# A change to a kernel

A Trainium2 kernel in raw Bass. Each change is traced through the code before it is run; then its result is given, and at the end why.

## The inputs

From the reference program:

~~~python
kernel_name = 'mk_hybrid_d1_jaxref_r8_6f90a3'
~~~

The reference program's inputs, by name, type and shape:

~~~text
L0_attn_a_x: float32 [4, 1024, 128]
L0_attn_a_w_attn: float32 [256, 128]
L0_attn_a_b_attn: float32 [256]
L0_attn_a_w_k2: float32 [128, 128]
L0_attn_a_b_k2: float32 [128]
L0_attn_a_w_proj: float32 [128, 128]
L0_attn_a_b_proj: float32 [128]
L0_attn_b_W_in: float32 [128, 512]
L0_attn_b_conv_w: float32 [256, 1, 4]
L0_attn_b_conv_b: float32 [256]
L0_attn_b_W_x: float32 [256, 96]
L0_attn_b_W_dt: float32 [64, 256]
L0_attn_b_b_dt: float32 [256]
L0_attn_b_A_log: float32 [256, 16]
L0_attn_b_D: float32 [256]
L0_attn_b_W_out: float32 [256, 128]
L0_ffn_sw1: float32 [128, 256]
L0_ffn_sw2: float32 [128, 256]
L0_ffn_sw3: float32 [256, 128]
L0_ffn_ew1: float32 [8, 128, 256]
L0_ffn_ew2: float32 [8, 128, 256]
L0_ffn_ew3: float32 [8, 256, 128]
L0_ffn_rw: float32 [128, 8]
L0_ffn_rb: float32 [8]
~~~

## The kernel

This version passes the check below. Parts that the changes do not touch are left out, as marked.

~~~python
from contextlib import ExitStack
import concourse.bass as bass
from concourse import mybir
ALU = mybir.AluOpType
ACT = mybir.ActivationFunctionType
AX = mybir.AxisListType
F32 = mybir.dt.float32
BF16 = mybir.dt.bfloat16
I32 = mybir.dt.int32
P = 128
B, T, D = 4, 1024, 128
N = B * T
HEADS, HD = 16, 8
GH = 4
GPB = HEADS // GH
GROUPS = B * GPB
BLK = T // P
PARTS = 3
# ... lines 19 to 24 left out
UNIT = 512
# ... lines 26 to 28 left out
class Mem:
# ... lines 30 to 32 left out
    def sb(self, name, shape, dt=F32):
        return self.ctx.enter_context(self.nc.sbuf_tensor(f"{self.stage}_{name}", shape, dt))
    def ps(self, name, shape, dt=F32):
        return self.ctx.enter_context(self.nc.psum_tensor(f"{self.stage}_{name}", shape, dt))
    def sem(self, name):
        self.sems.append(self.held.enter_context(self.nc.semaphore(f"{self.stage}_{name}")))
        return self.sems[-1]
# ... lines 40 to 56 left out
    def pair(self, name):
        return [self.sem(f"{name}{k}") for k in range(2)]
class Turns:
    def __init__(self, eng, name, strides, room=4, first=0):
        self.eng = eng
        self.kept = {s: eng.alloc_register(f"{name}_turn_x{s}") for s in strides}
        self.scratch = [eng.alloc_register(f"{name}_value{n}") for n in range(room)]
# ... lines 64 to 93 left out
def constants(nc, m, dram):
    c = {}
    c["ident"] = m.sb("ident", [P, P])
    c["identb"] = m.sb("identb", [P, P], BF16)
# ... lines 98 to 101 left out
    filled, made, zero_stored = m.sem("filled"), m.sem("made"), m.sem("zero_stored")
# ... lines 103 to 128 left out
def project(nc, dram, c, a):
    with ExitStack() as ctx:
# ... lines 131 to 142 left out
        rstd = [m.sb(f"rstd{k}", [P, UPT]) for k in range(2)]
# ... lines 144 to 148 left out
        parts = [m.sb(f"parts{k}", [P, 2, PARTS, UNIT], BF16) for k in range(2)]
# ... lines 150 to 154 left out
        veps_ready, passed = m.pair("veps"), m.sem("passed")
# ... lines 156 to 259 left out
                    turned = nc.tensor.transpose(psw[:, j * P:(j + 1) * P], wrow[:, j, :], c["ident"][:])
# ... lines 261 to 272 left out
                            turned = nc.tensor.transpose(psx[k][:, j * P:(j + 1) * P], xn[k][:, j, :], c["ident"][:])
# ... lines 274 to 353 left out
    ch, j = UNITS[u]
    at = max(j * P, ch * QW)
# ... lines 356 to 391 left out
def spread(numbers, steps):
    cost = slot_costs()
    slots = [(s, p) for s in steps for p in range(3)]
    total, at, out = sum(cost[q] for q in slots), 0, {}
    for q in slots:
        at += cost[q]
        done = sum(len(v) for v in out.values())
# ... lines 399 to 432 left out
    before = sum(kept(p, q) for p in range(g) for q in range(RPP))
# ... lines 434 to 462 left out
def attention(nc, dram, c, early, a):
    with ExitStack() as ctx:
# ... lines 465 to 482 left out
        filled, passed, ones_ready, ones_stored = (m.sem(n) for n in ("filled", "passed", "ones_ready", "ones_st"))
# ... lines 484 to 491 left out
        split = [dram["parts"][q * PARTS:(q + 1) * PARTS].rearrange("s b (g d h) t -> (b g) s d (h t)", g=GPB, h=GH) for q in range(2)]
# ... lines 493 to 522 left out
            nc.tensor.transpose(turned_max(bank), nparts[:].rearrange("p s n -> p (s n)"), c["identb"][:]).then_inc(rows_done, 1)
# ... lines 524 to 529 left out
                done = nc.tensor.transpose(ps_rows[bank][:, b * P:(b + 1) * P], o[ch][:, b * P:(b + 1) * P], c["ident"][:])
# ... lines 531 to 664 left out
        def widen(pool, g, k, loads):
            pool.wait_ge(v_loaded[k % 2], loads * 16)
            if g >= 2:
                pool.wait_ge(pv_done, (g - 1) * UPG)
            pool.sem_inc(passed, 1)
            nc.gpsimd.tensor_copy(vw[k % 2][:, :, :, 0:HD + 1].rearrange("p j h n -> p (j h) n"),
                                  vc[k % 2][:].rearrange("p j (h n) -> p (j h) n", h=GH)).then_inc(v_wide, 1)
# ... lines 672 to 762 left out
def memory(nc, dram, c, early, a):
    with ExitStack() as ctx:
# ... lines 765 to 790 left out
        state_done, state_ready, a_done, a_ready, y_done = (m.sem(n) for n in ("state_done", "state_ready", "a_done", "a_ready", "y_done"))
        raw_ready, last_ready = m.sem("raw_ready"), m.sem("last_ready")
        ys_ready, p_done, xb_ready, x1_ready, passed, passed_sp = (m.sem(n) for n in ("ys_ready", "p_done", "xb_ready", "x1_ready", "passed", "passed_sp"))
# ... lines 794 to 836 left out
            nc.tensor.matmul(out, yt[k][:, b, :], c["ident"][:], start=True, stop=False, skip_group_check=True)
# ... lines 838 to 862 left out
                done = nc.tensor.transpose(ps_p[:, b, :], kaT[half // 2 % 2][:, at:at + P], c["ident"][:])
# ... lines 864 to 907 left out
        with nc.Block() as block:
# ... lines 909 to 916 left out
                nc.tensor.transpose(ps_p[:, 0, :], wrow[:], c["ident"][:]).then_inc(w_turned, 1)
# ... lines 918 to 985 left out
            def _(pool):
                def widen(i):
                    k = i % 2
                    pool.wait_ge(e_ready, i + 1)
                    if i >= 2:
                        pool.wait_ge(y_done, (i - 1) * BLK)
                    pool.sem_inc(passed, 1)
                    for r in range(GH):
                        nc.gpsimd.tensor_copy(ew[k][:].rearrange("p j (g h) n -> p j g h n", h=GH)[:, :, :, r, r * HD:(r + 1) * HD],
                                              e[k][:].rearrange("p j (g h d) -> p j g h d", g=GPB, h=GH)[:, :, :, r, :]).then_inc(ew_ready, 1)
# ... lines 996 to 1026 left out
TILES_IN = N // P
# ... lines 1028 to 1042 left out
DEEP = 8
# ... lines 1044 to 1061 left out
def route(nc, dram, c, a, stage, src, w, w_loaded, count, t):
    with ExitStack() as ctx:
# ... lines 1064 to 1066 left out
        ones, before = m.sb("ones", [P, P], BF16), m.sb("before", [P, P], BF16)
        x = [m.sb(f"x{k}", [P, UPT, D]) for k in range(DEEP)]
        stats, mv = m.sb("stats", [P, UPT, 6]), m.sb("mv", [P, TILES_IN, 2])
        rstd, veps, power = (m.sb(n, [P, TILES_IN]) for n in ("rstd", "veps", "power"))
# ... lines 1071 to 1093 left out
        x_loaded, stored = [m.sem(f"x_ld{k}") for k in range(DEEP)], m.pair("stored")
# ... lines 1095 to 1100 left out
        made, step_dve, tabled, passed = m.sem("made"), m.sem("step_dve"), m.sem("tabled"), m.sem("passed")
# ... lines 1102 to 1185 left out
                done = nc.tensor.transpose(ps_x[:, j * P:(j + 1) * P], xn[u % DEEP][:, 0, j, 0:D], c["ident"][:])
# ... lines 1187 to 1219 left out
        def twin_act(act, u):
            k = u % DEEP
            act.wait_ge(xn_ready, u * UPT + UPT)
            nc.scalar.activation(xn[k][:, 1, :, 0:D], xn[k][:, 0, :, 0:D], ACT.Copy).then_inc(twin_ready, 1)
# ... lines 1224 to 1231 left out
        def pads(eng, sem, experts):
# ... lines 1233 to 1236 left out
        with nc.Block() as block:
            @block.sync
            def _(sp):
# ... lines 1240 to 1255 left out
                for u in range(UNITS_IN):
                    sp.wait_ge(base_ready, u + 1)
                    sp.dma_start(unit_of(dram["base"], u), base[u % 2][:]).then_inc(stored[u % 2], 16)
# ... lines 1259 to 1263 left out
                for k in range(2):
                    sp.wait_ge(stored[k], UNITS_IN // 2 * 16)
# ... lines 1266 to 1284 left out
            def _(dve):
                dve.wait_ge(ready, 5)
                nc.vector.tensor_copy(before[:], c["strict"][:, 0, :]).then_inc(set_up, 1)
                for free in (region, count):
                    nc.vector.tensor_scalar(free[:], number[:, 0, :], float(REGION), None, ALU.mult).then_inc(set_up, 1)
# ... lines 1290 to 1297 left out
                for s in range(UNITS_IN + 2):
# ... lines 1299 to 1301 left out
                    if s == UNITS_IN:
                        dve.wait_ge(count_ready, UNITS_IN)
                        nc.vector.tensor_tensor(count[:], count[:], region[:], ALU.subtract).then_inc(count_ready, 1)
                        dve.wait_ge(count_ready, UNITS_IN + 1)
                        nc.vector.tensor_copy(counti[:], count[0:1, :]).then_inc(counted, 1)
                    if s == UNITS_IN + 1:
                        dve.wait_ge(made, 4)
# ... lines 1309 to 1339 left out
            def _(pool):
# ... lines 1341 to 1346 left out
                def rstd_of(g):
                    at = group_of(GROUP_ENDS[g] - 1)
                    pool.wait_ge(veps_ready, g + 1)
                    pool.sem_inc(passed, 1)
                    nc.gpsimd.tensor_tensor(rstd[:, at], veps[:, at], power[:, at], ALU.pow).then_inc(rstd_ready, 1)
# ... lines 1352 to 1355 left out
                nc.gpsimd.iota(t["tile"][:], pattern=[[1, TILES_EX], [0, EXPERTS]], base=0, channel_multiplier=0,
                               allow_small_or_imprecise_dtypes=True).then_inc(made, 1)
                nc.gpsimd.iota(t["enum"][:], pattern=[[0, TILES_EX], [1, EXPERTS]], base=0, channel_multiplier=0,
                               allow_small_or_imprecise_dtypes=True).then_inc(made, 1)
                nc.gpsimd.memset(t["onesv"][:], 1.0).then_inc(made, 1)
                nc.gpsimd.iota(t["idle"][:], pattern=[[ROWS, TILES_EX]], base=IDLE - FULL * ROWS, channel_multiplier=0,
                               allow_small_or_imprecise_dtypes=True).then_inc(made, 1)
                rstd_of(1)
                for u in range(UNITS_IN):
# ... lines 1365 to 1370 left out
                    pool.sem_inc(passed, 1)
# ... lines 1372 to 1389 left out
def make_table(nc, dve, t, count, step_dve, tabled):
# ... lines 1391 to 1394 left out
    def did(done):
        nonlocal steps
        steps += 1
        done.then_inc(step_dve, 1)
        dve.wait_ge(step_dve, steps)
# ... lines 1400 to 1419 left out
def run_experts(nc, dram, c, stage, w, w_loaded, t, base, base_loaded):
    with ExitStack() as ctx:
# ... lines 1422 to 1432 left out
        step, passed = m.sem("step"), m.sem("passed")
# ... lines 1434 to 1453 left out
        with nc.Block() as block:
            @block.sync
            def _(sp):
# ... lines 1457 to 1459 left out
                def body(i, at, q, on):
                    if past(i, 1):
                        sp.wait_ge(sent[q], now(i * (SUB * 16)))
                        sp.sem_inc(step, 1)
# ... lines 1464 to 1467 left out
            def _(dve):
                dve.wait_ge(w_loaded, 4 * 16)
                turns = Turns(dve, stage + "_dve", EXPERT_STRIDES, first=1)
                def body(i, at, q, on):
# ... lines 1472 to 1477 left out
                    if on[1]:
# ... lines 1479 to 1483 left out
                        nc.vector.tensor_tensor(hid[z][:], act1[z][:], ps_h[1][z][:], ALU.mult).then_inc(hid_ready, 1)
                pipeline(body, turns, dve, [0, 1])
            @block.tensor
            def _(pe):
# ... lines 1488 to 1490 left out
                def body(i, at, q, on):
# ... lines 1492 to 1503 left out
                    if on[1]:
# ... lines 1505 to 1509 left out
                        for n, said in enumerate((h1_done, h2_done)):
                            for h in range(HC):
                                done = nc.tensor.matmul(ps_h[n][z][:, h, :], w12[z][:, n * HIDDEN + h * P:n * HIDDEN + (h + 1) * P], xT[z][:], start=True, stop=True)
                            done.then_inc(said, 1)
# ... lines 1514 to 1518 left out
                            done = nc.tensor.transpose(ps_x[q % 2][:, j * P:(j + 1) * P], x[q][:, j, 0:D], c["ident"][:])
# ... lines 1520 to 1522 left out
            def _(act):
                turns = Turns(act, stage + "_act", EXPERT_STRIDES, first=1)
                def body(i, at, q, on):
# ... lines 1526 to 1541 left out
                    if on[0]:
# ... lines 1543 to 1545 left out
                        nc.scalar.activation(xT[q % 2][:], ps_x[q % 2][:, 0:ROWS], ACT.Copy).then_inc(xT_ready, 1)
                pipeline(body, turns, act, [0, 1, 3])
            @block.gpsimd
            def _(pool):
                turns = Turns(pool, stage + "_pool", sorted(set(EXPERT_STRIDES + [SUB * AHEAD])), first=1)
                def body(i, at, q, on):
                    s = i * AHEAD + q
                    for j in range(SUB):
                        pool.wait_ge(out_ready, now(s * SUB + (j + 1)))
                        pool.sem_inc(passed, 1)
# ... lines 1556 to 1561 left out
def join(nc, dram, stage, dst, base, base_loaded):
    with ExitStack() as ctx:
# ... lines 1564 to 1569 left out
        both_ready, out_ready, stored = m.sem("both"), m.sem("out"), m.sem("stored")
# ... lines 1571 to 1574 left out
        with nc.Block() as block:
            @block.sync
            def _(sp):
                for u in range(units):
                    sp.dma_start(wide(y[0][:, u, :]), unit_of(dram["ey"], u)).then_inc(y_loaded[u], 16)
                for u in range(units):
                    sp.wait_ge(out_ready, u + 1)
                    sp.dma_start(unit_of(dst, u), wide(out[u][:])).then_inc(stored, 16)
                sp.wait_ge(stored, units * 16)
# ... lines 1584 to 1602 left out
        dram[name] = nc.dram_tensor(f"{name}_dram", shape, dt).ap()
# ... lines 1604 to 1606 left out
INNER, STATES, TAPS, DT_RANK = 256, 16, 4, 64
CH = INNER // P
CPI = P // STATES
SETS = 32 // CPI
QUADS = 4
PER_HALF = SETS * QUADS
PER_BATCH = CH * PER_HALF
# ... lines 1614 to 1621 stand in the diff
PE_AT = {0: [("conv0", 0)], 2: [("conv1", 0)], 3: [("out", 0)], 4: [("out", 1)], 6: [("z0", 0), ("z1", 0), ("turn", 1)],
         7: [("conv0", 1)], 8: [("conv1", 1)], 10: [("dr", 0)], 11: [("dt0", 0), ("dt1", 0)], 12: [("z0", 1), ("z1", 1)],
# ... lines 1624 to 1638 stand in the diff
        n = 2 * (phase - 1 if part in ("out", "residual", "store") else phase + 1) + k
        if part == "finish":
            n = phase - k
        if part in ("sum", "stats", "rstd") and n < OPENED:
            continue
        if 0 <= n < (B if part == "finish" else HALVES):
            out.append((part, n))
    return out
def bank_turns():
    out = list(PE_FIRST)
    for phase in range(B):
# ... lines 1650 to 1655 left out
def kept_by(part, n):
    at = turn_of(part, n)
    return sum((p == "out") == (part == "out") for p, _ in TURNS[:at + 1])
def scan(nc, dram, c, a, kept, dst):
    with ExitStack() as ctx:
        m = Mem(nc, ctx, "ssm")
        win, wconv = m.sb("win", [P, 2 * INNER]), m.sb("wconv", [P, TAPS, INNER])
        src = [dram["base"], dram["ey"][0:N, :], dram["ey"][N:TOP * N, :]]
        conv_b, dt_b, skip = m.sb("conv_b", [P, CH]), m.sb("dt_b", [P, CH]), m.sb("skip", [P, CH])
# ... lines 1665 to 1671 stand in the diff
        stats, mv = m.sb("stats", [P, UPT, 6]), [m.sb(f"mv{k}", [P, UPT, 2]) for k in range(2)]
        veps, power, scaled = (m.sb(n, [P, UPT]) for n in ("veps", "power", "scaled"))
        rstd, shift = [m.sb(f"rstd{k}", [P, UPT]) for k in range(2)], [m.sb(f"shift{k}", [P, UPT]) for k in range(2)]
# ... lines 1675 to 1682 stand in the diff
        delta = m.sb("delta", [P, CH, UNIT])
        wide = [m.sb(f"wide{s}", [P, T]) for s in range(WIDE_RING)]
        decay = [m.sb(f"decay{s}", [P, T]) for s in range(DECAY_RING)]
        h = [m.sb(f"h{s}", [P, T]) for s in range(H_RING)]
        hc = m.sb("hc", [P, HC_RING, T])
        taps = hc[:, 0, :].rearrange("p (o t) -> p o t", t=TAPS)
        alog, by_state = hc[0:PER_BATCH, 1, 0:P], hc[0:PER_BATCH, 2, 0:P]
        out = [m.sb(f"out{k}", [P, UPT, D]) for k in range(2)]
        ps_u = [m.ps(f"ps_u{s}", [P, T]) for s in range(2)]
        ps_y = m.ps("ps_y", [P, T])
        ps_m = [m.ps(f"ps_m{s}", [P, UNIT]) for s in range(2)]
        conv_loaded, w_loaded, w_ready, filled, made, passed, passed_sp = (m.sem(n) for n in ("conv_ld", "w_ld", "w_ready", "filled", "made", "passed", "passed_sp"))
        a_turned, a_ready = m.sem("a_turned"), m.sem("a_ready")
        x_loaded, x_kept, xr_loaded, out_stored = (m.pair(n) for n in ("x_ld", "x_kept", "xr_ld", "out_st"))
        half_summed, x_summed, stat, mean, veps_ready, rstd_ready, scaled_ready, shift_ready = (m.sem(n) for n in (
# ... lines 1698 to 1706 stand in the diff
        def dtx_of(n):
            return work[n % 2][:, 0:CH, :]
        def soft_of(n):
            return work[n % 2][:, CH:, :]
        def did(n, ch=CH - 1):
            return n + CH + 1 if n >= 2 else 2 * ch + n + 1
        def some(n, ch):
# ... lines 1714 to 1722 stand in the diff
            b, s = t // PER_BATCH, t % PER_BATCH
            return b, s // PER_HALF, s % PER_HALF // QUADS, s % QUADS
        def unit_of(t, n):
            return t[n * UNIT:(n + 1) * UNIT, :].rearrange("(j p) d -> p j d", p=P)
        def cols(n):
            return slice(n % 2 * UNIT, (n % 2 + 1) * UNIT)
# ... lines 1729 to 1736 left out
        def prepare_pe(part, n):
# ... lines 1738 to 1742 left out
                    done = nc.tensor.transpose(bank[:, j * P:(j + 1) * P], xn[:, j, :], c["ident"][:])
# ... lines 1744 to 1765 left out
            else:
                ch = int(part[-1])
                nc.tensor.wait_ge(bank_kept, kept_by("dr", n))
# ... lines 1769 to 1771 left out
        def prepare_act(act, part, n, ch=CH - 1):
            b, k, at = n // 2, n % 2, some(n, ch)
            if part == "norm":
# ... lines 1775 to 1777 left out
                if n >= 2:
                    act.wait_ge(bank_done, turn_of("dt1", n - 1 - k) + 1)
                for j in range(UPT):
                    nc.scalar.activation(xn[:, j, :], x[k][:, j, :], ACT.Identity, bias=shift[k][:, j:j + 1],
                                         scale=rstd[k][:, j:j + 1]).then_inc(xn_ready, 1)
                return
            if part == "silu":
                act.wait_ge(bank_kept, kept_by("z1", n))
                if b >= 2:
                    act.wait_ge(bank_done, turn_of("out", 2 * b - 3) + 1)
                    act.wait_ge(u_ready, did(2 * (b - 1) - 1))
                nc.scalar.activation(gated[b % 2][:, :, cols(n)], work[n % 2][:], ACT.Silu).then_inc(gated_ready, 1)
                return
            if part == "abs":
                act.wait_ge(bank_kept, kept_by(f"dt{ch}", n))
                nc.scalar.activation(soft_of(n)[:, at], dtx_of(n)[:, at], ACT.Abs).then_inc(abs_ready, 1)
                return
            if part == "exp":
                act.wait_ge(abs_ready, did(n) if n >= 2 else CH * n + ch + 1)
                nc.scalar.activation(soft_of(n)[:, at], soft_of(n)[:, at], ACT.Exp, scale=-1.0).then_inc(exp_ready, 1)
                return
            if part == "ln":
# ... lines 1800 to 1816 stand in the diff
                done = nc.scalar.activation(xnT[:, TAPS - 1 + k * UNIT:TAPS - 1 + (k + 1) * UNIT], bank[:], ACT.Copy)
# ... lines 1818 to 1824 stand in the diff
            elif part == "dr":
                done = nc.scalar.activation(dr, bank[0:DT_RANK, :], ACT.Copy)
            elif part == "b":
                if b >= 2:
                    act.wait_ge(dbx_done, (b - 1) * PER_BATCH)
                done = nc.scalar.activation(bb[b % 2][:, cols(n)], bank[:], ACT.Copy)
            elif part == "c":
                if b >= 2:
                    act.wait_ge(hc_done, (b - 1) * PER_BATCH)
                done = nc.scalar.activation(cb[b % 2][:, cols(n)], bank[:], ACT.Copy)
# ... lines 1835 to 1839 left out
        def prepare_dve(dve, part, n, ch=CH - 1):
            b, k, at = n // 2, n % 2, some(n, ch)
            if part == "stats":
# ... lines 1843 to 1848 left out
                dve.sem_inc(passed, 1)
                for j in range(UPT):
                    nc.vector.bn_aggr(mv[k][:, j, :], stats[:, j, :]).then_inc(mean, 1)
            else:
                dve.wait_ge(ln_ready, did(n, ch))
                if n >= 2:
                    dve.wait_ge(u_ready, did(n - 1))
                    dve.wait_ge(delta_stored[1 - k], ((n - 1) // 2 + 1) * 16)
                    dve.wait_ge(delta_begun[0], 16)
                nc.vector.scalar_tensor_tensor(delta_of(n)[:, at], dtx_of(n)[:, at], 0.0, soft_of(n)[:, at], ALU.max, ALU.add).then_inc(delta_ready, 1)
        def sum_x(eng, ops, n):
            b, k = n // 2, n % 2
            first, second = halves_of(n)
            eng.wait_ge(x_loaded[k], (b + 1) * 48)
            eng.sem_inc(passed, 1)
            ops.tensor_tensor(first[:], first[:], second[:], ALU.add).then_inc(half_summed, 1)
            eng.wait_ge(half_summed, n + 1)
            eng.sem_inc(passed, 1)
            ops.tensor_tensor(x[k][:], x[k][:], first[:], ALU.add).then_inc(x_summed, 1)
        def make_u(eng, ops, n, ch=CH - 1):
# ... lines 1869 to 1886 stand in the diff
            pool.wait_ge(shift_ready, n)
            if n >= 2:
                pool.wait_ge(xn_ready, (n - 1) * UPT)
            pool.sem_inc(passed, 1)
            nc.gpsimd.tensor_scalar(veps[:], mv[k][:, :, 1], EPS, 1.0, ALU.add, ALU.mult).then_inc(veps_ready, 1)
            pool.wait_ge(veps_ready, n + 1)
            pool.sem_inc(passed, 1)
            nc.gpsimd.tensor_tensor(rstd[k][:], veps[:], power[:], ALU.pow).then_inc(rstd_ready, 1)
            pool.wait_ge(rstd_ready, n + 1)
            pool.sem_inc(passed, 1)
            nc.gpsimd.tensor_tensor(scaled[:], mv[k][:, :, 0], rstd[k][:], ALU.mult).then_inc(scaled_ready, 1)
            pool.wait_ge(scaled_ready, n + 1)
            pool.sem_inc(passed, 1)
            nc.gpsimd.tensor_scalar(shift[k][:], scaled[:], -1.0, 1.0, ALU.mult, ALU.mult).then_inc(shift_ready, 1)
        def prepare_pool(pool, part, n):
            if part == "sum":
# ... lines 1903 to 1927 stand in the diff
            if j == 0:
                if group:
                    nc.tensor.wait_ge(yg_ready, group // SETS)
                for at in (0, UNIT):
                    nc.tensor.matmul(ps_y[:, at:at + UNIT], wskip[:, ch, :], gated[b % 2][:, ch, at:at + UNIT],
                                     start=True, stop=False, skip_group_check=True)
            nc.tensor.wait_ge(hc_done, (group + 1) * QUADS)
            for at in (0, UNIT):
                for q in range(QUADS):
                    done = nc.tensor.matmul(ps_y[32 * q:32 * q + 32, at:at + UNIT], gather[:, j, :],
                                            hc[:, (group * QUADS + q) % HC_RING, at:at + UNIT],
                                            start=False, stop=j == SETS - 1, skip_group_check=True)
# ... lines 1940 to 1949 left out
        def make_decay(act, t):
            b, ch, j, q = of_item(t)
            act.wait_ge(wide_loaded[t % WIDE_RING], (t // WIDE_RING + 1) * 16)
# ... lines 1953 to 1955 left out
            nc.scalar.activation(decay[t % DECAY_RING][:], wide[t % WIDE_RING][:], ACT.Exp, scale=aneg[:, at:at + 1]).then_inc(decay_ready, 1)
        def scan_item(dve, t):
# ... lines 1958 to 1960 left out
            dve.wait_ge(u_spread, t + 1)
            nc.vector.tensor_tensor(ps_u[t % 2][:], ps_u[t % 2][:], bb[b % 2][:], ALU.mult).then_inc(dbx_done, 1)
# ... lines 1963 to 1966 left out
            nc.vector.tensor_tensor_scan(h[t % H_RING][:], decay[t % DECAY_RING][:], ps_u[t % 2][:], 0.0,
                                         ALU.mult, ALU.add).then_inc(scan_done, 1)
        def weigh(pool, t):
            b = t // PER_BATCH
            if t % PER_BATCH == 0:
# ... lines 1972 to 1980 stand in the diff
            pool.wait_ge(scan_done, t + 1)
            pool.sem_inc(passed, 1)
            nc.gpsimd.tensor_tensor(hc[:, t % HC_RING, :], h[t % H_RING][:], cb[b % 2][:], ALU.mult).then_inc(hc_done, 1)
        def finish(dve, b, ch):
            v = b * CH + ch
            dve.wait_ge(y_done, (v + 1) * SETS)
            z = gated[b % 2][:, CH + ch, :]
            nc.vector.tensor_tensor(z, ps_y[:], z, ALU.mult).then_inc(yg_ready, 1)
# ... lines 1989 to 1994 left out
        def load_x(sp, n):
            b, k = n // 2, n % 2
            if n >= 2:
# ... lines 1998 to 2000 left out
                sp.sem_inc(passed_sp, 1)
            for to, what in zip([x[k]] + halves_of(n), src):
                sp.dma_start(to[:], unit_of(what, n)).then_inc(x_loaded[k], 16)
        def keep_x(sp, n):
            sp.wait_ge(x_summed, n + 1)
            sp.sem_inc(passed_sp, 1)
            sp.dma_start(unit_of(kept, n), x[n % 2][:]).then_inc(x_kept[n % 2], 16)
        def store_delta(sp, n, ch=CH - 1):
            at = some(n, ch)
            sp.wait_ge(delta_ready, did(n, ch))
# ... lines 2011 to 2033 stand in the diff
                for k in range(2):
                    sp.wait_ge(delta_begun[k], 16)
            elif t % PER_BATCH == 0 or t == PER_HALF:
                for k in range(2):
                    sp.wait_ge(delta_stored[k], (b + 1) * 16)
            if t >= WIDE_RING:
                sp.wait_ge(decay_ready, t - WIDE_RING + 1)
                sp.sem_inc(passed_sp, 1)
            at = ch * P + q * 32 + j * CPI
            sp.dma_start(wide[t % WIDE_RING][:],
                         dram["delta"][b, at:at + CPI, :].unsqueeze(0).broadcast_to([STATES, CPI, T])).then_inc(wide_loaded[t % WIDE_RING], 16)
        def load_residual(sp, n):
# ... lines 2046 to 2048 left out
            sp.sem_inc(passed_sp, 1)
            sp.dma_start(out[k][:], unit_of(kept, n)).then_inc(xr_loaded[k], 16)
        def store_out(sp, n):
            sp.wait_ge(out_ready, n + 1)
            sp.sem_inc(passed_sp, 1)
            sp.dma_start(unit_of(dst, n), out[n % 2][:]).then_inc(out_stored[n % 2], 16)
        with nc.Block() as block:
            @block.sync
            def _(sp):
                load_x(sp, 0)
                sp.dma_start(win[:], a["W_in"]).then_inc(conv_loaded, 16)
                sp.dma_start(taps, a["conv_w"].rearrange("n o t -> o n t").broadcast_to([P, INNER, TAPS])).then_inc(conv_loaded, 16)
                load_x(sp, 1)
                sp.dma_start(conv_b[:], a["conv_b"].rearrange("(c p) -> p c", p=P), allow_slow_non_contiguous=True).then_inc(conv_loaded, 16)
                loads = [(alog, a["A_log"].rearrange("(g c) n -> g (c n)", c=CPI)),
# ... lines 2064 to 2069 left out
                for n in range(2):
                    keep_x(sp, n)
                load_x(sp, 2)
                keep_x(sp, 2)
# ... lines 2074 to 2091 stand in the diff
                            load_residual(sp, n)
                        elif part == "store":
                            store_out(sp, n)
                        elif part == "load":
# ... lines 2096 to 2113 stand in the diff
                    store_out(sp, n)
                for k in range(2):
                    sp.wait_ge(out_stored[k], B * 16)
            @block.tensor
            def _(pe):
                m.wipe(pe)
                def parts(phase, s):
# ... lines 2121 to 2128 left out
                for part, n in PE_FIRST[1:7]:
                    prepare_pe(part, n)
                pe.wait_ge(w_loaded, 6 * 16)
                for part, n in PE_FIRST[7:13]:
# ... lines 2133 to 2142 stand in the diff
                    prepare_pe(part, n)
                pe.wait_ge(a_ready, 2)
                spread_u(0)
                for t in range(ITEMS):
                    if t + 1 < ITEMS:
                        spread_u(t + 1)
                    group, rest = divmod(t - QUADS + 1 - SUM_LAG, QUADS)
                    if rest == 0 and group >= 0:
                        sum_states(group)
                    parts(t // PER_BATCH, t % PER_BATCH)
                sum_states(ITEMS // QUADS - 1)
# ... lines 2154 to 2156 left out
            def _(dve):
                def parts(phase, s):
# ... lines 2159 to 2169 left out
                for tap in range(TAPS):
                    nc.vector.tensor_tensor(wconv[:, tap, :], win[:, 0:INNER], taps[:, :, tap], ALU.mult).then_inc(w_ready, 1)
# ... lines 2172 to 2174 left out
                nc.vector.tensor_copy(by_state.rearrange("g (n c) -> g n c", c=CPI),
                                      alog.rearrange("g (c n) -> g n c", n=STATES)).then_inc(w_ready, 1)
                nc.vector.tensor_copy(wbc[:], wx[:, :, DT_RANK:].unsqueeze(3).broadcast_to([P, CH, 2 * STATES, CPI])).then_inc(w_ready, 1)
                for ch in range(CH):
                    nc.vector.tensor_scalar(wskip[:, ch, :], c["ident"][:], skip[:, ch:ch + 1], None, ALU.mult).then_inc(w_ready, 1)
                for n in range(2, 4):
                    prepare_dve(dve, "stats", n)
                for ch in range(CH):
                    for n in range(2):
                        prepare_dve(dve, "delta", n, ch)
                    for n in range(2):
                        make_u(dve, nc.vector, n, ch)
# ... lines 2187 to 2196 stand in the diff
                finish(dve, B - 1, CH - 1)
                for n in (HALVES - 2, HALVES - 1):
                    add_x(dve, n)
            @block.scalar
            def _(act):
                def parts(phase, s):
                    for part, n in of_phase(ACT_AT, phase, s):
                        prepare_act(act, part, n)
                for part, n in (("norm", 0), ("turn", 0), ("norm", 1)):
                    prepare_act(act, part, n)
# ... lines 2207 to 2212 left out
                for ch in range(CH):
                    prepare_act(act, "abs", 0, ch)
                for part, n in (("dr", 1), ("dt0", 1), ("dt1", 1)):
                    prepare_act(act, part, n)
                for ch in range(CH):
                    prepare_act(act, "abs", 1, ch)
                for ch in range(CH):
                    for n in range(2):
                        prepare_act(act, "exp", n, ch)
                act.wait_ge(a_turned, 2)
                nc.scalar.activation(aneg[:], ps_y[:, 0:PER_BATCH], ACT.Exp).then_inc(a_ready, 1)
                for ch in range(CH):
# ... lines 2225 to 2242 stand in the diff
                for t in range(2):
                    make_decay(act, t)
                for t in range(ITEMS):
                    if t + 2 < ITEMS:
                        make_decay(act, t + 2)
                    parts(t // PER_BATCH, t % PER_BATCH)
            @block.gpsimd
            def _(pool):
                def parts(phase, s):
                    for part, n in of_phase(POOL_AT, phase, s):
                        prepare_pool(pool, part, n)
# ... lines 2254 to 2260 stand in the diff
                for n in range(2):
                    make_rstd(pool, n)
                for n in range(2, 4):
                    sum_x(pool, nc.gpsimd, n)
                    make_rstd(pool, n)
                for t in range(ITEMS):
                    weigh(pool, t)
                    parts(t // PER_BATCH, t % PER_BATCH)
        m.leave()
def build(nc, x, w_attn, b_attn, w_k2, b_k2, w_proj, b_proj, W_in, conv_w, conv_b, W_x, W_dt, b_dt, A_log, D_skip, W_out,
          sw1, sw2, sw3, ew1, ew2, ew3, rw, rb, y):
    rows = x.rearrange("b t d -> (b t) d")
    def scratch(name, shape, dt=F32):
        return nc.dram_tensor(name, shape, dt).ap()
# ... lines 2275 to 2282 stand in the diff
        m = Mem(nc, ctx, "const")
        c = constants(nc, m, dram)
        routing_scratch(nc, m, dram, ("ffn1", "ffn2"))
        project(nc, dram, c, {"x": rows, "w_attn": w_attn, "b_attn": b_attn, "w_k2": w_k2, "b_k2": b_k2})
        with ExitStack() as held:
            early, rest = Early(nc, held), {"x": rows, "w_proj": w_proj, "b_proj": b_proj}
            attention(nc, dram, c, early, rest)
            memory(nc, dram, c, early, rest)
# ... lines 2291 to 2317 left out
~~~

## The check

Each version is built for the chip and then run in the instruction-level simulator with its race detector on. The run must end, and the outputs must be finite and agree with the reference within bounds. A version can fail by a data race, a semaphore race, a deadlock, NaN or inf, wrong values, a read of memory that it has not written, or a refusal by the build. The simulator fills memory that was never written with NaN and refuses most reads of bytes that still belong to an earlier tile.

## Change 1, to the kernel above

~~~diff
--- before.py
+++ after.py
@@ -1614,8 +1614,6 @@
 ITEMS = B * PER_BATCH
 WIDE_RING, DECAY_RING, H_RING, HC_RING = 4, 3, 3, 6
 SUM_LAG = 2
-SROWS_U = PARTS * 32
-LOADS = PARTS * 16
 OPENED = 4
 PE_FIRST = [("turn", 0), ("conv0", 0), ("turn", 1), ("conv1", 0), ("z0", 0), ("z1", 0), ("conv0", 1), ("dr", 0), ("conv1", 1),
             ("dt0", 0), ("dt1", 0), ("z0", 1), ("z1", 1), ("dr", 1), ("dt0", 1), ("dt1", 1), ("b", 0), ("c", 0), ("b", 1), ("c", 1), ("turn", 2)]
@@ -1624,15 +1622,15 @@
          15: [("dr", 1)], 16: [("dt0", 1), ("dt1", 1)], 18: [("b", 0)], 19: [("c", 0)], 20: [("b", 1)], 22: [("c", 1)], 30: [("turn", 2)]}
 ACT_AT = {0: [("conv0", 0)], 2: [("conv1", 0)], 4: [("norm", 1)], 6: [("z0", 0), ("z1", 0), ("turn", 1)], 7: [("silu", 0), ("conv0", 1)],
           8: [("conv1", 1)], 10: [("dr", 0)], 11: [("dt0", 0), ("dt1", 0)], 12: [("z0", 1), ("z1", 1), ("abs", 0), ("exp", 0), ("ln", 0)],
-          13: [("silu", 1)], 15: [("high", 0), ("dr", 1)], 16: [("dt0", 1), ("dt1", 1)], 17: [("middle", 0), ("abs", 1), ("exp", 1), ("ln", 1)],
-          18: [("b", 0)], 19: [("c", 0)], 20: [("b", 1)], 21: [("high", 1)], 22: [("c", 1)], 23: [("middle", 1)], 29: [("norm", 2)],
+          13: [("silu", 1)], 15: [("dr", 1)], 16: [("dt0", 1), ("dt1", 1)], 17: [("abs", 1), ("exp", 1), ("ln", 1)],
+          18: [("b", 0)], 19: [("c", 0)], 20: [("b", 1)], 22: [("c", 1)], 29: [("norm", 2)],
           30: [("turn", 2)]}
 DVE_AT = {2: [("finish", 1), ("stats", 1)], 4: [("out", 0)], 5: [("out", 1)], 13: [("delta", 0)], 18: [("finish", 0), ("delta", 1)],
           27: [("stats", 2)]}
-POOL_AT = {0: [("sum", 1)], 2: [("rstd", 1)], 13: [("u", 0)], 15: [("rest", 0)], 17: [("low", 0)], 19: [("u", 1)], 21: [("rest", 1)],
-           23: [("low", 1)], 25: [("sum", 2)], 27: [("rstd", 2)]}
+POOL_AT = {0: [("sum", 1)], 2: [("rstd", 1)], 13: [("u", 0)], 19: [("u", 1)],
+           25: [("sum", 2)], 27: [("rstd", 2)]}
 SP_AT = {0: [("residual", 0), ("residual", 1)], 2: [("keep", 1)], 4: [("load", 2)], 6: [("store", 0), ("store", 1)], 14: [("delta", 0)],
-         19: [("delta", 1), ("split", 0)], 20: [("stack", 0)], 25: [("split", 1)], 26: [("stack", 1)], 27: [("keep", 2)], 28: [("load", 3)]}
+         19: [("delta", 1)], 27: [("keep", 2)], 28: [("load", 3)]}
 def of_phase(table, phase, s):
     out = []
     for part, k in table.get(s, []):
@@ -1665,7 +1663,7 @@
         aneg = m.sb("aneg", [P, PER_BATCH])
         wx, wbc = m.sb("wx", [P, CH, DT_RANK + 2 * STATES]), m.sb("wbc", [P, CH, 2 * STATES, CPI])
         wdt, wout, wskip = m.sb("wdt", [DT_RANK, INNER]), m.sb("wout", [P, CH, D]), m.sb("wskip", [P, CH, P])
-        spread = m.sb("spread", [SROWS_U, SETS, STATES, CPI], BF16)
+        spread = m.sb("spread", [P, SETS, STATES, CPI])
         gather = m.sb("gather", [P, SETS, 32])
         x = [m.sb(f"x{k}", [P, UPT, D]) for k in range(2)]
         half = [m.sb(f"half{n}", [P, UPT, D]) for n in range(TOP)]
@@ -1675,8 +1673,7 @@
         xn = m.sb("xn", [P, UPT, D])
         xnT = m.sb("xnT", [P, TAPS - 1 + T])
         work = [m.sb(f"work{k}", [P, 2 * CH, UNIT]) for k in range(2)]
-        parts = m.sb("parts", [P, PARTS, CH, UNIT], BF16)
-        stack = [m.sb(f"stack{k}", [SROWS_U, CH, QUADS, T], BF16) for k in range(2)]
+        u = [m.sb(f"u{k}", [P, CH, T]) for k in range(2)]
         gated = [m.sb(f"gated{k}", [P, 2 * CH, T]) for k in range(2)]
         dr = xn[0:DT_RANK].rearrange("p j d -> p (j d)")
         bb, cb = ([m.sb(f"{n}{k}", [P, T]) for k in range(2)] for n in ("bb", "cb"))
@@ -1698,9 +1695,7 @@
             "half", "x_sum", "stat", "mean", "veps", "rstd", "scaled", "shift"))
         xn_ready, bank_done, bank_kept, gated_ready = (m.sem(n) for n in ("xn", "bank_done", "bank_kept", "gated"))
         abs_ready, exp_ready, ln_ready, delta_ready, u_ready = (m.sem(n) for n in ("abs", "exp", "ln", "delta", "u"))
-        delta_stored, split_stored, stacked = m.pair("delta_st"), m.pair("split_st"), m.pair("stacked")
-        delta_begun, split_begun, stack_begun = m.pair("delta_be"), m.pair("split_be"), m.pair("stack_be")
-        high_ready, rest_ready, middle_ready, low_ready = (m.sem(n) for n in ("high", "rest", "middle", "low"))
+        delta_stored, delta_begun = m.pair("delta_st"), m.pair("delta_be")
         wide_loaded = [m.sem(f"wide{s}") for s in range(WIDE_RING)]
         u_spread, decay_ready, dbx_done, scan_done, hc_done, y_done = (m.sem(n) for n in ("u_spread", "decay", "dbx", "scan", "hc", "y_done"))
         yg_ready, out_ready = m.sem("yg"), m.sem("out")
@@ -1714,9 +1709,6 @@
             return slice(0, CH) if n >= 2 else slice(ch, ch + 1)
         def delta_of(n):
             return hc[:, 5, :].rearrange("p (c t) -> p c t", t=UNIT) if n == 1 else delta[:]
-        def parts_of(n):
-            return hc[:, 3:5, :].rearrange("p s t -> p (s t)").bitcast(BF16)[:, 0:PARTS * CH * UNIT].rearrange(
-                "p (s c t) -> p s c t", c=CH, t=UNIT) if n == 1 else parts[:]
         def halves_of(n):
             return out if n == 1 else half
         def of_item(t):
@@ -1800,17 +1792,6 @@
                 act.wait_ge(exp_ready, did(n, ch))
                 nc.scalar.activation(soft_of(n)[:, at], soft_of(n)[:, at], ACT.Ln, bias=1.0).then_inc(ln_ready, 1)
                 return
-            if part == "high":
-                act.wait_ge(u_ready, did(n, ch))
-                if n >= 2:
-                    act.wait_ge(split_stored[1 - k], ((n - 1) // 2 + 1) * 16)
-                    act.wait_ge(split_begun[0], 16)
-                nc.scalar.activation(parts_of(n)[:, 0, at], dtx_of(n)[:, at], ACT.Copy).then_inc(high_ready, 1)
-                return
-            if part == "middle":
-                act.wait_ge(rest_ready, did(n, ch))
-                nc.scalar.activation(parts_of(n)[:, 1, at], soft_of(n)[:, at], ACT.Copy).then_inc(middle_ready, 1)
-                return
             act.wait_ge(bank_done, turn_of(part, n) + 1)
             bank = bank_of(part, n)
             if part == "turn":
@@ -1818,7 +1799,7 @@
             elif part in ("conv0", "conv1"):
                 ch = int(part[-1])
                 if n >= 2:
-                    act.wait_ge(low_ready, did(n - 2))
+                    act.wait_ge(u_ready, did(n - 2))
                 done = nc.scalar.activation(work[n % 2][:, ch, :], bank[:], ACT.Identity, bias=conv_b[:, ch:ch + 1])
             elif part in ("z0", "z1"):
                 done = nc.scalar.activation(work[n % 2][:, CH + int(part[-1]), :], bank[:], ACT.Copy)
@@ -1869,18 +1850,10 @@
             at = some(n, ch)
             eng.wait_ge(delta_ready, did(n, ch))
             eng.wait_ge(gated_ready, n + 1)
+            if n >= 4:
+                eng.wait_ge(u_spread, (n // 2 - 1) * PER_BATCH)
             eng.sem_inc(passed, 1)
-            ops.tensor_tensor(dtx_of(n)[:, at], delta_of(n)[:, at], gated[n // 2 % 2][:, at, cols(n)], ALU.mult).then_inc(u_ready, 1)
-        def make_rest(eng, ops, n, ch=CH - 1):
-            at = some(n, ch)
-            eng.wait_ge(high_ready, did(n, ch))
-            eng.sem_inc(passed, 1)
-            ops.tensor_tensor(soft_of(n)[:, at], dtx_of(n)[:, at], parts_of(n)[:, 0, at], ALU.subtract).then_inc(rest_ready, 1)
-        def make_low(eng, ops, n, ch=CH - 1):
-            at = some(n, ch)
-            eng.wait_ge(middle_ready, did(n, ch))
-            eng.sem_inc(passed, 1)
-            ops.tensor_tensor(parts_of(n)[:, 2, at], soft_of(n)[:, at], parts_of(n)[:, 1, at], ALU.subtract).then_inc(low_ready, 1)
+            ops.tensor_tensor(u[n // 2 % 2][:, at, cols(n)], delta_of(n)[:, at], gated[n // 2 % 2][:, at, cols(n)], ALU.mult).then_inc(u_ready, 1)
         def make_rstd(pool, n):
             k = n % 2
             pool.wait_ge(mean, (n + 1) * UPT)
@@ -1903,25 +1876,17 @@
                 sum_x(pool, nc.gpsimd, n)
             elif part == "rstd":
                 make_rstd(pool, n)
-            elif part == "u":
+            else:
                 make_u(pool, nc.gpsimd, n)
-            elif part == "rest":
-                make_rest(pool, nc.gpsimd, n)
-            else:
-                make_low(pool, nc.gpsimd, n)
         def spread_u(t):
             b, ch, j, q = of_item(t)
-            if t == 0:
-                for k in range(2):
-                    nc.tensor.wait_ge(stack_begun[k], LOADS)
-            elif t % PER_BATCH == 0 or t == PER_HALF:
-                for k in range(2):
-                    nc.tensor.wait_ge(stacked[k], (b + 1) * LOADS)
+            if t % PER_BATCH == 0 or t == PER_HALF:
+                nc.tensor.wait_ge(u_ready, did(2 * b + 1, ch))
             if t >= 2:
                 nc.tensor.wait_ge(scan_done, t - 1)
             for at in (0, UNIT):
-                done = nc.tensor.matmul(ps_u[t % 2][:, at:at + UNIT], spread[:, j].rearrange("p n c -> p (n c)"),
-                                        stack[b % 2][:, ch, q, at:at + UNIT], start=True, stop=True)
+                done = nc.tensor.matmul(ps_u[t % 2][:, at:at + UNIT], spread[32 * q:32 * q + 32, j].rearrange("p n c -> p (n c)"),
+                                        u[b % 2][32 * q:32 * q + 32, ch, at:at + UNIT], start=True, stop=True)
             done.then_inc(u_spread, 1)
         def sum_states(group):
             b, ch, j, _ = of_item(group * QUADS)
@@ -1972,9 +1937,6 @@
                 pool.wait_ge(bank_kept, kept_by("c", 2 * b + 1))
             if t >= HC_RING:
                 pool.wait_ge(y_done, (t - HC_RING) // QUADS + 1)
-            if t == 3:
-                pool.wait_ge(split_stored[1], 16)
-                pool.wait_ge(split_begun[1], 16)
             if t == 5:
                 pool.wait_ge(delta_stored[1], 16)
                 pool.wait_ge(delta_begun[1], 16)
@@ -2011,23 +1973,6 @@
             sp.sem_inc(passed_sp, 1)
             said = delta_begun if n < 2 and ch == 0 else delta_stored
             sp.dma_start(dram["delta"][n // 2, :, cols(n)].rearrange("(c p) t -> p c t", p=P)[:, at], delta_of(n)[:, at]).then_inc(said[n % 2], 16)
-        def store_split(sp, n, ch=CH - 1):
-            at = some(n, ch)
-            sp.wait_ge(low_ready, did(n, ch))
-            sp.sem_inc(passed_sp, 1)
-            said = split_begun if n < 2 and ch == 0 else split_stored
-            sp.dma_start(dram["split"][n // 2, :, :, cols(n)].rearrange("s (c p) t -> p s c t", p=P)[:, :, at],
-                         parts_of(n)[:, :, at]).then_inc(said[n % 2], 16)
-        def stack_u(sp, n, ch=CH - 1):
-            b, at = n // 2, some(n, ch)
-            stored, said = (split_begun, stack_begun) if n < 2 and ch == 0 else (split_stored, stacked)
-            sp.wait_ge(stored[n % 2], (b + 1) * 16)
-            if b >= 2:
-                sp.wait_ge(u_spread, (b - 1) * PER_BATCH)
-            sp.sem_inc(passed_sp, 1)
-            for s in range(PARTS):
-                sp.dma_start(stack[b % 2][32 * s:32 * s + 32, at, :, cols(n)],
-                             dram["split"][b, s, :, cols(n)].rearrange("(c q r) t -> r c q t", q=QUADS, r=32)[:, at]).then_inc(said[n % 2], 16)
         def widen(sp, t):
             b, ch, j, q = of_item(t)
             if t == 0:
@@ -2074,18 +2019,10 @@
                 load_x(sp, 3)
                 for n in range(2):
                     store_delta(sp, n, 0)
-                for t in range(2):
-                    widen(sp, t)
-                for n in range(2):
-                    store_split(sp, n, 0)
-                for n in range(2):
-                    stack_u(sp, n, 0)
-                for t in range(2, WIDE_RING):
+                for t in range(WIDE_RING):
                     widen(sp, t)
                 for n in range(2):
                     store_delta(sp, n, 1)
-                for n in range(2):
-                    store_split(sp, n, 1)
                 def parts(phase, s):
                     for part, n in of_phase(SP_AT, phase, s):
                         if part == "residual":
@@ -2096,18 +2033,12 @@
                             load_x(sp, n)
                         elif part == "keep":
                             keep_x(sp, n)
-                        elif part == "delta":
+                        else:
                             store_delta(sp, n)
-                        elif part == "split":
-                            store_split(sp, n)
-                        else:
-                            stack_u(sp, n)
                 for t in range(ITEMS):
                     parts(t // PER_BATCH, t % PER_BATCH)
                     if t + WIDE_RING < ITEMS:
                         widen(sp, t + WIDE_RING)
-                    if t in (2, 4):
-                        stack_u(sp, t // 2 - 1, 1)
                 for n in (HALVES - 2, HALVES - 1):
                     load_residual(sp, n)
                 for n in (HALVES - 2, HALVES - 1):
@@ -2133,10 +2064,10 @@
                     prepare_pe(part, n)
                 pe.wait_ge(w_ready, TAPS + 1)
                 nc.tensor.transpose(ps_y[:, 0:PER_BATCH], by_state, c["ident"][0:PER_BATCH, 0:PER_BATCH]).then_inc(a_turned, 1)
-                pe.wait_ge(made, PARTS)
+                pe.wait_ge(made, QUADS)
                 for j in range(SETS):
                     done = nc.tensor.matmul(ps_y[:, PER_BATCH + 32 * j:PER_BATCH + 32 * j + 32], spread[0:32, j].rearrange("p n c -> p (n c)"),
-                                            c["identb"][0:32, 0:32], start=True, stop=True)
+                                            c["ident"][0:32, 0:32], start=True, stop=True)
                 done.then_inc(a_turned, 1)
                 pe.wait_ge(w_ready, TAPS + 2 + CH)
                 for part, n in PE_FIRST[13:]:
@@ -2187,10 +2118,6 @@
                     if ch == 0:
                         dve.wait_ge(a_ready, 1)
                         nc.vector.tensor_scalar(aneg[:], aneg[:], -1.0, None, ALU.mult).then_inc(a_ready, 1)
-                    for n in range(2):
-                        make_rest(dve, nc.vector, n, ch)
-                    for n in range(2):
-                        make_low(dve, nc.vector, n, ch)
                 for t in range(ITEMS):
                     scan_item(dve, t)
                     parts(t // PER_BATCH, t % PER_BATCH)
@@ -2225,18 +2152,10 @@
                     for n in range(2):
                         prepare_act(act, "ln", n, ch)
                 prepare_act(act, "b", 0)
-                for n in range(2):
-                    prepare_act(act, "high", n, 0)
                 prepare_act(act, "c", 0)
-                for n in range(2):
-                    prepare_act(act, "middle", n, 0)
                 prepare_act(act, "b", 1)
-                for n in range(2):
-                    prepare_act(act, "high", n, 1)
                 prepare_act(act, "c", 1)
                 prepare_act(act, "norm", 2)
-                for n in range(2):
-                    prepare_act(act, "middle", n, 1)
                 prepare_act(act, "turn", 2)
                 nc.scalar.activation(gather[:].rearrange("p j n -> p (j n)"), ps_y[:, PER_BATCH:PER_BATCH + SETS * 32], ACT.Copy).then_inc(a_ready, 1)
                 act.wait_ge(a_ready, 3)
@@ -2254,7 +2173,7 @@
                 nc.gpsimd.memset(power[:], -0.5).then_inc(filled, 1)
                 nc.gpsimd.memset(spread[:], 0.0).then_inc(filled, 1)
                 pool.wait_ge(filled, 3)
-                for r in range(PARTS):
+                for r in range(QUADS):
                     nc.gpsimd.affine_select(out=spread[:], in_=spread[:], compare_op=ALU.not_equal, fill=1.0, base=-32 * r,
                                             pattern=[[-CPI, SETS], [0, STATES], [-1, CPI]], channel_multiplier=1).then_inc(made, 1)
                     pool.wait_ge(made, r + 1)
@@ -2275,8 +2194,7 @@
     dram = {"xn": scratch("xn_dram", (N + 1, D)), "vp": scratch("vp_dram", (N, HEADS * (HD + 1))),
             "fT": scratch("fT_dram", (2, P, N)), "parts": scratch("parts_dram", (2 * PARTS, B, P, T), BF16),
             "yar": scratch("yar_dram", (N, D)), "x1": scratch("x1_dram", (N, D)),
-            "delta": scratch("delta_dram", (B, INNER, T)),
-            "split": scratch("split_dram", (B, PARTS, INNER, T), BF16)}
+            "delta": scratch("delta_dram", (B, INNER, T))}
     x2, x3 = scratch("x2_dram", (N, D)), scratch("x3_dram", (N, D))
     experts = {"sw1": sw1, "sw2": sw2, "sw3": sw3, "ew1": ew1, "ew2": ew2, "ew3": ew3, "rw": rw, "rb": rb}
     with ExitStack() as ctx:
~~~

### Trace

1. The diff in order.
- Constants: `SROWS_U` and `LOADS` go.
- Tables: `high`, `middle`, `rest`, `low`, `split` and `stack` leave the ACT, Pool and SP tables.
- Buffers: `spread` becomes fp32 `[P, SETS, STATES, CPI]`; `parts` and `stack` go; `u[0..1]`, `[P, CH, T]` fp32, arrive.
- Semaphores: the split, stack, high, rest, middle and low ones go.
- `parts_of` (hc slots 3 and 4) goes.
- ACT: the `high` and `middle` branches go; conv waits `u_ready` instead of `low_ready`.
- `make_u` writes `u`, with a `u_spread` wait for n >= 4; `make_rest` and `make_low` go.
- `spread_u` waits `u_ready` and uses 32-row slices of `spread` and `u`.
- `weigh`: the t == 3 waits go.
- SP: the split and stack DMAs go, and the widen prologue is merged.
- PE prologue: `made` to QUADS, fp32 identity.
- DVE and ACT prologues: the rest/low and high/middle calls go.
- Pool: four `affine_select` calls. DRAM `split` goes.

2. Constants: CPI = 128/16 = 8, SETS = 4, PER_HALF = 16, PER_BATCH = 32. Per partition the change drops 6144 bytes (`parts`) and 32768 (`stack`), and adds 16384 (`u`) and 1024 (`spread`). Space shrinks, so no sum is needed.

3. Is the new spread matrix right? Calls r = 0..3 put 1.0 where p - 32r - 8j - c = 0, so every 32-row block holds the same selector. The transposed product for set j yields u[32q + 8j + c] on output partition 8n + c. `widen` takes channel `ch * P + q * 32 + j * CPI` + c, the same one. `pe.wait_ge(made, QUADS)` covers the four increments. The gather matmul pairs fp32 with fp32 identity rows 0..31. Values close.

4. Are the operands legal? Both start at partition 0, 32, 64 or 96 with K = 32. The Trainium skill's tensor engine page allows row tiles at those four starts. Each matmul writes 512 fp32, one bank. Different row tiles of one tiling mode must not write one quadrant of a bank at the same time: item t+2 shares `ps_u` with t but waits `scan_done` >= t+1, so item t has been scanned. Closed.

5. Does PE read `u` only after its writes? `did(0,0)`=1, `did(1,0)`=2, `did(0,1)`=3, `did(1,1)`=4, `did(2)`=5, `did(3)`=6. At t = 0 PE waits for 2 (channel block 0, both halves); at t = 16 for 4; at t = 32 for 6; at t = 96, `did(7)` = 10, the last. The first four increments come from DVE, later ones from Pool. Pool's fifth follows `delta_ready` 5, and the DVE instruction giving it waits `u_ready` >= `did(1)` = 4. The two sources are ordered.

6. Reuse of `u`: n = 4 overwrites `u[0]` after `u_spread` >= 32, when all items of batch 0 have been spread; n = 6 waits for 64, all of batch 1. Pool reaches n = 4 at t = 32 + 13 = 45, so PE is not blocked behind it. Closed.

7. Reuse of `work`: conv0 for n = 2 waits `u_ready` >= `did(0)` = 3. `make_u` waited on the delta that read both parts of `work`, so both reads are over. The next reader of the product is now `u`, not `work`. Closed.

8. hc slots: slots 3 and 4 no longer have an early tenant, so the t == 3 waits have nothing to guard. Slot 5 still holds delta 1: `weigh` at t == 5 waits both stores, and `scan_done` >= 6 comes from the DVE queue behind the `make_u` reads. The Trainium skill's PSUM page calls that queue strict FIFO. Closed.

9. SP progress: stores of channel 0, `widen` 0..3 (the first waits both `delta_begun`), then stores of channel 1. `widen(16)`, issued at t = 12, waits `delta_stored` >= 16, already issued. No cycle appears.

10. The removed ACT calls carried waits. Which orders went with them? `a_ready` has increments on two engines:
- ACT: `nc.scalar.activation(aneg[:], ps_y[:, 0:PER_BATCH], ACT.Exp).then_inc(a_ready, 1)`;
- DVE: after `dve.wait_ge(a_ready, 1)`, the multiply by -1.0, `.then_inc(a_ready, 1)`;
- ACT: the `gather` copy, `.then_inc(a_ready, 1)`.
Waiters: DVE for 1, PE `pe.wait_ge(a_ready, 2)`, ACT `act.wait_ge(a_ready, 3)`.

11. Before the change, was the gather increment behind the DVE one? `middle` waited `rest_ready`, and `make_rest` for ch = 0 stood after the multiply on DVE. The gather copy stood after all `middle` calls of the prologue. So the multiply came first, through a semaphore, and value 2 could only mean exp plus multiply.

12. After the change ACT runs exp of `aneg`, the `ln` calls, `b` 0, `c` 0, `b` 1, `c` 1, `norm` 2, `turn` 2, then the gather copy. Does any of these wait on DVE past the multiply?
- `ln` waits `exp_ready`, ACT's own.
- `b` and `c` for batch 0 skip their b >= 2 waits and wait `bank_done` from PE.
- `norm` 2 waits `bank_done` of `dt1` n = 1; its shift comes from Pool, which needs `mean` of n = 2. DVE issues stats 2 and 3 before the delta loop, hence before the multiply.
- `turn` 2 waits `bank_done`.
The PE lines inside `prepare_pe` are partly left out; the printed ones wait `bank_kept` from ACT, and the projections have no use for `u` or `aneg`. No printed path leads from the multiply to the gather copy.

13. By hand: exp raises `a_ready` to 1. DVE still has delta 0, delta 1, `make_u` 0 and 1 of ch = 0 in front of the multiply, and these wait on ACT's `ln`. If ACT reaches the gather first, `a_ready` goes to 2 by the gather and PE passes its wait without the multiply. If DVE is first, 2 means the multiply. PE's wait at 2 can thus be met by either increment. DVE's wait at 1 is safe, since exp precedes gather on ACT; ACT's wait at 3 needs all increments, so `make_decay` still reads a finished `aneg`. Values would survive; the semaphore order does not.

14. Could PE's own position save it? PE's wait follows `turn` 2 in `PE_FIRST`, and ACT's gather follows ACT's `turn` 2 copy. Neither waits on the multiply, and nothing holds the gather until PE has passed. The new `u_ready` >= 2 wait comes after the `a_ready` wait, so it cannot order it.

15. Weighing: data, space, operands and progress close. The one opening is `pe.wait_ge(a_ready, 2)`, which lost its order when the `middle` calls left ACT between the multiply and the gather copy. It exists however timing falls, unless an unprinted wait closes it. The forecast is a semaphore race on `a_ready`, with some room for an unseen ordering line.

Verdict before the run: it fails with a semaphore race (chance of passing: 30 in 100).

### Result

The version failed with a semaphore race.

~~~text
SemaphoreRace: Activation (I-16386) increments semaphore 197:ssm_a_ready from 2 to 3 and is not ordered after PE (I-14282)'s wait for it >= 2, which can be met by DVE (I-15384) (incremented it to 2) and also by this update: on hardware the wait may pass after either.
~~~

## Trying a fix

Steps 10 to 13 found it. In the message, I-16386 is ACT's `gather` copy, I-15384 DVE's multiply of `aneg`, and I-14282 PE's `pe.wait_ge(a_ready, 2)`. The copy needs the order after the multiply that the removed `middle` calls gave, so ACT waits for 2 before it.

~~~diff
--- before.py
+++ after.py
@@ -2158,4 +2158,5 @@
                 prepare_act(act, "norm", 2)
                 prepare_act(act, "turn", 2)
+                act.wait_ge(a_ready, 2)
                 nc.scalar.activation(gather[:].rearrange("p j n -> p (j n)"), ps_y[:, PER_BATCH:PER_BATCH + SETS * 32], ACT.Copy).then_inc(a_ready, 1)
                 act.wait_ge(a_ready, 3)
~~~

Before the copy only exp and the multiply can raise `a_ready`, so the new wait at 2 counts both, and the third increment follows the two that PE's wait counts. The multiply depends on channel 0's delta and `make_u`, whose printed ACT inputs precede the new wait, so no cycle shows. Counts and space stay. The remaining risk is a later fault that this one hid, such as an order lost with the split and stack transfers. Chance of passing: 80 in 100.

The patched version passed the check.

The pass confirms that the added wait ends the race, and shows no second fault in the simulator; the patched version was not run on a chip. The patch cures the fault with a real order. The `gather` copy can no longer run before or beside the multiply, and ACT's wait for 3 follows the copy anyway. Raising PE's wait to 3 would be another place to mend.

## Why change 1 failed

A wait for a count tolerates an increment it did not count if that increment is ordered after the wait, or after the increments that it counted. Before the change the second condition held: `middle` waited `rest_ready`, and `make_rest` for ch = 0 stood behind the multiply on DVE.

On a chip likely only the checker objects (not run): `spread_u` reads neither `aneg` nor `gather`. By t = 5 PE has waited `scan_done` >= 5, and those scans consume decays that ACT makes after `act.wait_ge(a_ready, 3)`. The scan's wait on `decay_ready` is left out.

The trace in hindsight. The forecast before the run was right. Steps 10 to 13 decided it, and step 14 ruled out PE's own position as a rescue. Recounted and holding: 6144, 32768, 16384 and 1024 bytes; `did` values 1 to 6 and 10; t = 45 for n = 4; `widen(16)` at t = 12.

Step 7 words one thing wrongly: `u` is where the product is now written, and its reader is PE in `spread_u`; the reuse of `work` closes all the same. Step 12 rested partly on left-out lines of `prepare_pe`; the message confirms that no unseen wait orders the pair. The patched version's pass supports steps 3 to 9 in the simulator only. The remark in step 13 that values would survive was not tested on the failing version.

To carry over. When a change deletes instructions, list the waits they carried, and for each semaphore raised by several engines or DMAs check whether every partial-count wait can still be met by only one set of increments.
